# A change to a kernel

A Trainium2 kernel in raw Bass. Each change is traced through the code before it is run; then its result is given, and at the end why.

## The inputs

From the reference program:

~~~python
kernel_name = 'mk_adj_preln_d2_adj_r2_905e27'
~~~

The reference program's inputs, by name, type and shape:

~~~text
x: float32 [3327, 256]
adj: float32 [3327, 3327]
L0_gnn_W: float32 [256, 256]
L0_gnn_b: float32 [256]
L1_gnn_W1: float32 [256, 64]
L1_gnn_W2: float32 [64, 64]
L1_gnn_W3: float32 [256, 64]
L1_gnn_U1: float32 [2, 256, 256]
L1_gnn_U2: float32 [2, 256, 256]
L1_gnn_U3: float32 [2, 256, 256]
L1_gnn_gamma: float32 [256]
L1_gnn_beta: float32 [256]
~~~

## The kernel

This version passes the check below. Parts that the changes do not touch are left out, as marked.

~~~python
import concourse.bass as bass
from concourse import mybir
from contextlib import ExitStack
FP32 = mybir.dt.float32
BF16 = mybir.dt.bfloat16
FP16 = mybir.dt.float16
I32 = mybir.dt.int32
ALU = mybir.AluOpType
ACT = mybir.ActivationFunctionType
AX = mybir.AxisListType
P = 128
N = 3327
D = 256
DA = 64
DC = D // P
NT = (N + P - 1) // P
NP = NT * P
TAIL = N - (NT - 1) * P
EPS = 1e-5
NUCLEUS = 0.9
DMA = 16
BITS = float(1 << 23)
FIRST_T = (0.67657238, 1.78427799)
FIRST_MEAN = (-0.63995741, -0.94682075)
FIRST = (24.118, -122.116)
MEAN_LEAST = -30.0
# ... lines 27 to 30 left out
AIM = (9.1, 7.7)
POWER = 1.62
SCALAR_POWER = 1.032
SCALAR_AIM = 0.03
SETTLED = 19.2
CEILING = 1.0001
CLIMB = (1.01, 1.02, 1.05, 1.3, 3.0)
WAYS = 10
# ... lines 39 to 45 stand in the diff
LOGIT_CHUNKS = [(c, min(CHUNK, NP - c)) for c in range(0, NP, CHUNK)]
NL = len(LOGIT_CHUNKS)
LOGITS_EARLY = list(range(min(2, NL)))
LOGITS_LATE = list(range(min(2, NL), NL))
# ... lines 50 to 55 left out
def graph_layers(nc, x, adj, w0, b0, w1, w2, w3, u1, u2, u3, gamma, beta, out):
    ctx = ExitStack()
    with ctx:
        def sb(name, shape, dt=FP32):
            return ctx.enter_context(nc.sbuf_tensor(name, shape, dt))
# ... lines 61 to 67 left out
        xcur = sb("xcur", [P, NT, D])
        parts = sb("parts", [P, NT, 2, D], FP16)
        both = sb("both", [P, NT, 2, 2 * D], FP16)
        k_t = sb("k_t", [P, NP])
# ... lines 72 to 78 stand in the diff
        terms = scraps[:, 0:N]
        flags_row = scraps[0:1, 0:4 * P].bitcast(FP32)
        probs_t = sb("probs_t", [P, NP])
        q_stage = sb("q_stage", [P, P])
# ... lines 83 to 86 left out
        ht = [sb(f"ht{b}", [P, D]) for b in range(2)]
# ... lines 88 to 91 left out
        unused = turned[:, :].bitcast(mybir.dt.uint8)[:, 0:N]
# ... lines 93 to 108 left out
        rstd = sb("rstd", [P, NT])
        row_n = sb("row_n", [P, NT])
        col_n = sb("col_n", [P, NT])
        deg_inv = sb("deg_inv", [P, NT])
# ... lines 113 to 124 stand in the diff
        bias = acts[:, 1:2]
        signs = acts[:, 2:3]
        lack = acts[:, 3:4]
# ... lines 128 to 135 stand in the diff
        sides = sb("sides", [P, 4])
        which = sb("which", [P, 4], I32)
        reach = sb("reach", [P, 2])
        weight = sb("weight", [P, 1])
        goal = cells[:, 0:1]
        under = sb("under", [P, 1])
        settled = sb("settled", [P, 1], I32)
        ceiling = sb("ceiling", [P, 1])
# ... lines 144 to 148 left out
        sorted_e = sb("sorted_e", [P, PICKS])
        prefix = sb("prefix", [P, PICKS + 1])
        mass = prefix[:, 0:1]
        ranks = sb("ranks", [P, 8])
        past = spare[:, WAYS * 8 + 0 * PICKS:WAYS * 8 + 1 * PICKS]
        taken = spare[:, WAYS * 8 + 1 * PICKS:WAYS * 8 + 2 * PICKS]
        equal = rest[:, WAYS * 8 - 8:WAYS * 8]
        junk = spare[:, WAYS * 8 + 2 * PICKS:WAYS * 8 + 3 * PICKS]
        taken_sum = cells[:, 2:3]
        tied = cells[:, 3:4]
        crowded = cells[:, 4:5]
        astray = sb("astray", [P, 1])
        top8 = sorted_e[:, 0:8]
        csum = prefix[:, 0:9]
        keep8 = sorted_e[:, 8:16]
        pick = sorted_e[:, 16:24]
        least = cells[:, 5:6]
        real_row = sb("real_row", [P, 1])
        top = cells[:, 7:8]
        kept = cells[:, 6:7]
        below = sb("below", [P, 1])
# ... lines 170 to 176 stand in the diff
        flip_ps = bank[0:2]
        pv_ps = bank[2]
        s_ps = bank[3]
        x_in = sem("x_in")
# ... lines 181 to 217 left out
        logits_copied = [sem(f"logits_copied_{n}") for n in range(2)]
        expo_ready = [sem(f"expo_ready_{n}") for n in range(2)]
        probs_ready = [sem(f"probs_ready_{n}") for n in range(2)]
# ... lines 221 to 238 left out
        xa_ready = [sem(f"xa_ready_{n}") for n in range(2)]
# ... lines 240 to 265 left out
        V, A, G, T = nc.vector, nc.scalar, nc.gpsimd, nc.tensor
        def tiles_loop(eng, body):
            with eng.Fori(0, NT // 2 - 1) as i:
                for b in range(2):
                    body(i * 2 + b, i, b)
            for b in range(2):
                body(NT - 2 + b, NT // 2 - 1, b)
        def is_last(t):
            return isinstance(t, int) and t == NT - 1
# ... lines 275 to 286 left out
        def _(sp):
# ... lines 288 to 291 left out
            sp.dma_start(xcur[0:TAIL, NT - 1, :], x[(NT - 1) * P:N, :]).then_inc(x_in, DMA)
# ... lines 293 to 346 left out
            sp.dma_start(out[(NT - 1) * P:N, :], xcur[0:TAIL, NT - 1, :]).then_inc(out_done, DMA)
            sp.wait_ge(out_done, DMA * 3)
        @block.gpsimd
        def _(pool):
# ... lines 351 to 371 left out
            pool.nop().then_inc(consts_ready, 1)
            def load_adj(t, m, b):
                pool.wait_ge(adj_flipped, (t - 1) * NA + 8)
                pool.wait_ge(x_in, DMA * 2)
                if is_last(t):
                    G.memset(natural[b][:, :], 0.0)
                    pool.drain()
                    pool.dma_start(natural[b][0:TAIL, 0:N], adj[(NT - 1) * P:N, :]).then_inc(nat_in[b], DMA)
                else:
                    pool.dma_start(natural[b][:, 0:N], adj[bass.ds(t * P, P), :]).then_inc(nat_in[b], DMA)
            tiles_loop(pool, load_adj)
            pool.wait_ge(x1_stored, DMA)
            def low_parts(t, m, b):
                pool.wait_ge(fb_ready[0], t + 2)
                G.tensor_tensor(tile4(both, t, 1), xfb[:, :], tile4(both, t, 0), ALU.subtract).then_inc(lo_ready[0], 1)
            tiles_loop(pool, low_parts)
        @block.scalar
        def _(act):
            act.wait_ge(var_ready, 1)
            A.activation(rstd[:, :], var[:, :], ACT.Sqrt).then_inc(std_ready, 1)
            for half, (t0, t1) in enumerate(HALVES):
                act.wait_ge(h_made, half + 1)
                A.activation(parts[:, t0:t1, 0, :], x1_all[:, t0:t1, :], ACT.Copy).then_inc(high_made, 1)
            def convolve(t, m, b):
                act.wait_ge(s_stored[b], DMA * (m + 1))
                for g, (k0, n) in enumerate(ADJ_GROUPS):
                    if g % 2:
                        act.wait_ge(adj_flipped, t * NA + g + 9)
                        A.activation(flat(s_tile[b][:, k0:k0 + n, :]), flip_ps[1][:, :].bitcast(BF16)[:, 0:n * P],
                                          ACT.Copy).then_inc(adj_moved_s, 1)
                act.wait_ge(conv_done, t + 1)
                A.activation(y_tile[:, :], s_ps[:, 0:D], ACT.Copy)
                A.activation(row_n[:, bass.ds(t, 1)], s_ps[:, D:D + 1], ACT.Copy).then_inc(conv_out, 1)
                act.wait_ge(conv_turned, t + 1)
                A.activation(flat(xt[:, :, :]), pv_ps[:, 0:D], ACT.Copy).then_inc(conv_turned_out, 1)
            tiles_loop(act, convolve)
            act.wait_ge(var_ready, 2)
            A.activation(rstd[:, :], var[:, :], ACT.Sqrt).then_inc(std_ready, 1)
# ... lines 410 to 412 left out
            def raw_query_key(t, half, steps, outs):
# ... lines 414 to 416 left out
                A.activation(k_t[r0:r1, bass.ds(t * P, P)], flip_ps[0][r0:r1, P:2 * P], ACT.Copy).then_inc(outs, 1)
            def second_query(t, half, steps, outs):
# ... lines 419 to 421 left out
                A.activation(q_stage[r0:r1, :], flip_ps[0][r0:r1, 2 * P:3 * P], ACT.Copy).then_inc(outs, 1)
                act.wait_ge(outs, t * 2 + 4)
                act.dma_start(dram_tile(q_dram[half], t), q_stage[r0:r1, :]).then_inc(q_stored[half], DMA)
            def first_query_key(t, m, b):
                act.wait_ge(first_turned, t + 3)
                A.activation(flat(xt[:, :, :]), pv_ps[:, D:2 * D], ACT.Copy).then_inc(first_x, 1)
# ... lines 428 to 430 left out
            act.wait_ge(x1_stored, DMA)
            for s in range(2):
                act.drain()
# ... lines 434 to 467 stand in the diff
                        act.drain()
                def diffused(t):
                    act.wait_ge(s_done[s], t + 3)
# ... lines 471 to 474 left out
                    last = A.activation(xfb[:, D:2 * D], s_ps[:, 0:D] if s == 0 else s_ps[:, D:2 * D], ACT.Copy,
                                        scale=col_inv[:, bass.ds(t, 1)])
                    if s == 0:
                        act.drain()
                        last = A.activation(tile4(both, t, 0), xfb[:, :], ACT.Copy)
                    last.then_inc(fb_ready[s], 1)
                def step(t, m, b):
                    more = not (isinstance(t, int) and t >= NT - 2)
                    for g, (k0, n) in enumerate(P_GROUPS):
                        act.wait_ge(p_flipped[s], t * NG + g + 2)
                        A.activation(probs_t[:, k0 * P:(k0 + n) * P], flip_ps[g % 2][:, 0:n * P], ACT.Copy).then_inc(p_moved[s], 1)
                    if more:
                        exponentials(t + 2, b)
                        refine(b, 0)
# ... lines 489 to 495 stand in the diff
                    act.wait_ge(fb_turned[s], t + 2)
                    if s == 0:
                        act.wait_ge(xa_ready[0], t + 3)
                        act.dma_start(dram_tile(xa_dram, t), ht[b][:, :]).then_inc(xa_stored[0][b], DMA)
                    act.wait_ge(x_turned[s], t + 1)
                    A.activation(flat(xfbt[:, :, :]), flip_ps[1][:, :], ACT.Copy)
                    A.activation(flat(xt[:, :, :]), pv_ps[:, D:2 * D], ACT.Copy).then_inc(x_t_ready[s], 1)
                    if s == 0:
                        query_key(t, 1, qk_step[0], qk_out[0])
                    if not is_last(t):
                        diffused(t + 1)
                    act.wait_ge(y_done[s], t + 2)
                    if s == 0:
                        act.wait_ge(y_stored[0], DMA * (t + 1))
                        A.activation(y_tile[:, :], pv_ps[:, 0:D], ACT.Copy).then_inc(y_out[0], 1)
                        act.wait_ge(y_out[0], t + 2)
                        act.dma_start(dram_tile(y_dram, t), y_tile[:, :]).then_inc(y_stored[0], DMA)
                    else:
                        A.activation(tile3(y_all, t), pv_ps[:, 0:D], ACT.Copy).then_inc(y_out[1], 1)
# ... lines 515 to 521 left out
            A.activation(rstd[:, :], var[:, :], ACT.Sqrt).then_inc(std_ready, 1)
        @block.tensor
        def _(pe):
# ... lines 525 to 528 left out
            def turn_convolved(t):
                pe.wait_ge(conv_out, t + 2)
                pe.wait_ge(proj_out, t + 1)
                for c in range(DC):
                    last = T.transpose(pv_ps[:, c * P:(c + 1) * P], y_tile[:, c * P:(c + 1) * P], ident[:, :])
                last.then_inc(conv_turned, 1)
            def project(t):
                pe.wait_ge(conv_turned_out, t + 1)
                for c in range(DC):
                    last = T.matmul(pv_ps[:, D:2 * D], xt[:, c, :], w0_sb[:, c, :], start=(c == 0), stop=(c == DC - 1))
                last.then_inc(proj_done, 1)
            def convolve(t, m, b, first=False):
# ... lines 541 to 546 left out
                for g, (k0, n) in enumerate(ADJ_GROUPS):
                    pe.wait_ge(adj_moved_s if g % 2 else adj_moved_v, t * (NA // 2) + g // 2 + 1)
                    view = flip_ps[g % 2][:, :].bitcast(BF16)
                    for k in range(n):
                        last = T.transpose(view[:, k * P:(k + 1) * P], natural[b][:, (k0 + k) * P:(k0 + k + 1) * P],
                                           ident_bf[:, :])
                    last.then_inc(adj_flipped, 1)
# ... lines 554 to 558 left out
                for k in range(NT):
# ... lines 560 to 562 left out
                    last = T.matmul(s_ps[:, D:D + 1], s_tile[b][:, k, :], ones_bf[:, :], start=False, stop=(k == NT - 1),
                                    skip_group_check=True)
                last.then_inc(conv_done, 1)
# ... lines 566 to 572 left out
            T.matmul(lg[0][:, 0:NT], zeros_bf[:, :], zeros_bf[:, 0:NT], start=False, stop=True, skip_group_check=True).then_inc(cols_done, 1)
            def query_key(t, half, steps, outs):
                for c in range(DC):
                    T.matmul(flip_ps[0][0:DA, 0:P], w1_sb[:, c, :], xt[:, c, :], start=(c == 0), stop=(c == DC - 1))
                for c in range(DC):
                    last = T.matmul(flip_ps[0][:, P:2 * P], flat(w3_sb[:, c, :, :]), xt[:, c, :], start=(c == 0),
                                    stop=(c == DC - 1))
                last.then_inc(steps, 1)
                pe.wait_ge(outs, t * 2 + 3)
                T.matmul(flip_ps[0][:, 2 * P:3 * P], flat(w2_sb[:, :, :]), qraw[:, :], start=True, stop=True).then_inc(steps, 1)
            def first_query_key(t, m, b):
                pe.wait_ge(tile_ready, t + 1)
                pe.wait_ge(first_qk_out, t * 2 + 2)
                for c in range(DC):
                    last = T.transpose(pv_ps[:, D + c * P:D + (c + 1) * P], ht[b][:, c * P:(c + 1) * P], ident[:, :])
                last.then_inc(first_turned, 1)
# ... lines 589 to 593 left out
            for s in range(2):
                r0, r1 = DA * s, DA * (s + 1)
                def logits(t, b, uses, chunks):
                    pe.wait_ge(q_in[s][b], DMA * uses)
                    for c in chunks:
                        c0, w = LOGIT_CHUNKS[c]
                        pe.wait_ge(logits_used[s], t * NL + c + 1)
                        for c1 in range(0, w, 512):
                            n = min(512, w - c1)
                            last = T.matmul(lg[c % 2][:, c1:c1 + n], q_tile[b][r0:r1, :], k_t[r0:r1, c0 + c1:c0 + c1 + n],
                                            start=True, stop=True)
                        last.then_inc(logits_ready[s], 1)
                def diffuse(t, b, uses):
# ... lines 607 to 609 left out
                    for k in range(NT):
                        for part in range(2):
                            last = T.matmul(s_ps[:, 0:width], s_tile[b][:, k, :], src[:, k, part, :],
                                            start=(k == 0 and part == 0), stop=(k == NT - 1 and part == 1))
                    last.then_inc(s_done[s], 1)
                def step(t, m, b):
                    more = not (isinstance(t, int) and t >= NT - 2)
                    if more:
                        logits(t + 2, b, m + 2, LOGITS_EARLY)
                    pe.wait_ge(probs_ready[s], t + 1)
                    for g, (k0, n) in enumerate(P_GROUPS):
                        if g >= 2:
                            pe.wait_ge(p_moved[s], t * NG + g - 1)
                        for k in range(n):
                            last = T.transpose(flip_ps[g % 2][:, k * P:(k + 1) * P],
                                               window[:, (k0 + k) * P:(k0 + k + 1) * P], ident[:, :])
                        last.then_inc(p_flipped[s], 1)
                    if more:
                        logits(t + 2, b, m + 2, LOGITS_LATE)
                    pe.wait_ge(y_out[s], t + 1)
                    pe.wait_ge(p_moved[s], (t + 1) * NG)
                    for k in range(NT):
                        last = T.matmul(pv_ps[:, 0:D], probs_t[:, k * P:(k + 1) * P], xcur[:, k, :], start=(k == 0),
                                        stop=(k == NT - 1))
                    last.then_inc(pv_done[s], 1)
                    pe.wait_ge(fb_ready[s], t + 2)
                    for c in range(2 * DC):
                        last = T.transpose(flip_ps[1][:, c * P:(c + 1) * P], xfb[:, c * P:(c + 1) * P], ident[:, :])
                    last.then_inc(fb_turned[s], 1)
                    if not is_last(t):
                        diffuse(t + 1, 1 - b, m + 1 + b)
                    pe.wait_ge(xa_ready[s], t + 3)
                    for c in range(DC):
                        last = T.transpose(pv_ps[:, D + c * P:D + (c + 1) * P], ht[b][:, c * P:(c + 1) * P], ident[:, :])
                    last.then_inc(x_turned[s], 1)
                    pe.wait_ge(x_t_ready[s], t + 1)
                    if s == 0:
                        query_key(t, 1, qk_step[0], qk_out[0])
                    if s == 0:
                        T.matmul(pv_ps[:, 0:D], ident[:, :], tile3(xcur, t), start=True, stop=False)
                    else:
                        pe.wait_ge(y_loaded[1], DMA * (t + 1))
                        T.matmul(pv_ps[:, 0:D], ident[:, :], y_in[:, :], start=True, stop=False)
                    for j, turned_part in enumerate((xfbt[:, 0:DC, :], xfbt[:, DC:2 * DC, :], xt[:, :, :])):
                        for c in range(DC):
                            last = T.matmul(pv_ps[:, 0:D], turned_part[:, c, :], u_sb[:, j, c, :], start=False,
                                            stop=(j == 2 and c == DC - 1))
                    last.then_inc(y_done[s], 1)
                    if s == 0:
                        pe.wait_ge(qk_out[0], (t + 1) * 2 + 2)
# ... lines 660 to 669 left out
        def _(dve):
# ... lines 671 to 693 left out
            def stds(n):
                dve.nop().then_inc(var_ready, 1)
# ... lines 696 to 710 left out
            for half, (t0, t1) in enumerate(HALVES):
# ... lines 712 to 714 left out
                V.scalar_tensor_tensor(out=h, in0=h, scalar=0.0, in1=over_features(rstd, t0, t1), op0=ALU.max,
                                            op1=ALU.mult).then_inc(h_made, 1)
# ... lines 717 to 721 left out
            dve.nop().then_inc(h_ready, 1)
            dve.wait_ge(consts_ready, 1)
            dve.wait_ge(weights_in, DMA * 7)
            def convolve(t, m, b):
# ... lines 726 to 731 left out
                V.tensor_tensor(tile3(s_tile[b], t), tile3(s_tile[b], t), ident_bf[:, :], ALU.add).then_inc(s_made, 1)
                dve.wait_ge(proj_done, t + 1)
                V.scalar_tensor_tensor(out=tile3(x1_all, t), in0=b0_sb[:, :], scalar=row_n[:, bass.ds(t, 1)],
                                            in1=pv_ps[:, D:2 * D], op0=ALU.mult, op1=ALU.add).then_inc(proj_out, 1)
# ... lines 736 to 756 left out
            dve.nop().then_inc(x1_ready, 1)
            norm_stats(x1_all)
            stds(2)
            def second_norm(t, m, b):
                dve.wait_ge(first_turned, t + 1)
                normalised(ht[b][:, :], tile3(x1_all, t), t)
                rectified_parts(t, ht[b][:, :])
                V.tensor_copy(tile3(xcur, t), ht[b][:, :]).then_inc(tile_ready, 1)
# ... lines 765 to 791 stand in the diff
                    if s == 0:
# ... lines 793 to 816 stand in the diff
                    V.scalar_tensor_tensor(out=weight[:, :], in0=bracket[:, 2:3], scalar=AIM[s], in1=bracket[:, 1:2],
                                           op0=ALU.mult, op1=ALU.add)
                    dve.drain()
# ... lines 820 to 826 stand in the diff
                        V.tensor_tensor(flags, flags, real_row[:, :], ALU.mult)
                        dve.drain()
                    V.tensor_copy(odd[:, 0:1], flags)
                    dve.drain()
                    V.transpose(odd_t[:, :], odd[:, :])
                    dve.drain()
                    V.tensor_reduce(out=odd_q[:, :], in_=odd_t[:, :], axis=AX.X, op=ALU.max)
                    dve.drain()
                    for q in range(4):
                        V.tensor_copy(odd4[0:1, q:q + 1], odd_q[32 * q:32 * q + 1, :])
                    dve.drain()
                    V.tensor_reduce(out=odd_n[:, :], in_=odd4[:, :], axis=AX.X, op=ALU.max)
                    dve.drain()
# ... lines 840 to 846 stand in the diff
                    dve.drain()
                    V.tensor_reduce(out=least[:, :], in_=pick[:, :], axis=AX.X, op=ALU.add)
                    dve.drain()
                    V.scalar_tensor_tensor(out=pick[:, :], in0=keep8[:, :], scalar=-1.0, in1=pick[:, :],
                                           op0=ALU.add, op1=ALU.add)
                    V.tensor_tensor(mass, mass, least[:, :], ALU.add)
# ... lines 853 to 865 stand in the diff
                    dve.drain()
                    V.max(out=sorted_e[:, 0:8], in_=best)
                    dve.drain()
                    V.match_replace(out=rest[:, :], in_to_replace=sorted_e[:, 0:8], in_values=best, imm_value=-1.0)
                    dve.drain()
                    V.max(out=sorted_e[:, 8:16], in_=rest[:, :])
                    dve.drain()
                    V.match_replace(out=rest[:, :], in_to_replace=sorted_e[:, 8:16], in_values=rest[:, :], imm_value=-1.0)
                    dve.drain()
                    V.max(out=sorted_e[:, 16:24], in_=rest[:, :])
# ... lines 876 to 883 stand in the diff
                                           op0=ALU.mult, op1=ALU.max, accum_out=below[:, :])
                    V.scalar_tensor_tensor(out=astray[:, :], in0=past[:, 0:1], scalar=1.0, in1=past[:, PICKS - 1:PICKS],
                                           op0=ALU.add, op1=ALU.subtract)
                    dve.drain()
                    V.tensor_scalar(junk, taken, below[:, :], 0.0, ALU.is_equal, ALU.add, accum_out=tied[:, :])
                    V.tensor_scalar(rest[:, 0:WAYS], eighths, below[:, :], 0.0,
                                    ALU.is_gt, ALU.add, accum_out=crowded[:, :])
                    dve.drain()
                def flag(ties):
                    if not ties:
                        V.scalar_tensor_tensor(out=tied, in0=tied, scalar=crowded, in1=astray[:, :], op0=ALU.add, op1=ALU.add)
                    else:
                        V.tensor_scalar(equal, ranks[:, :], tied, below[:, :], ALU.is_lt, ALU.mult)
                        V.tensor_scalar(tied, tied, 8.0, crowded, ALU.is_gt, ALU.add)
                        dve.drain()
                        V.tensor_tensor(tied, tied, astray[:, :], ALU.add)
# ... lines 900 to 914 stand in the diff
                    V.tensor_scalar(which[:, 1:2], past[:, 0:1], 0.0, None, ALU.is_gt)
                    dve.drain()
# ... lines 917 to 949 stand in the diff
                            evaluate(b, r)
                    if s == 1:
                        settle(b)
                    dve.wait_ge(p_flipped[s], t * NG + 1)
                    rank(b)
                    flag(s == 1)
                    V.tensor_copy(astray[:, :], tied).then_inc(flags_ready[s], 1)
                    take(b, s == 1)
                    dve.wait_ge(flags_in[s], DMA * (t + 1))
                    V.tensor_reduce(out=odd_n[:, :], in_=flags_row[0:1, 0:TAIL if is_last(t) else P], axis=AX.X, op=ALU.max)
                    dve.drain()
                    left = dve.alloc_register(nc.get_next_instruction_name() + "_left")
                    dve.reg_load(left, odd_n[0:1, 0:1])
# ... lines 963 to 1000 stand in the diff
                    dve.wait_ge(first_qk_out, 2 * NT + 2)
                else:
                    dve.wait_ge(qk_out[0], 2 * NT + 2)
                V.tensor_reduce(out=k_sum[r0:r1], in_=k_t[r0:r1, 0:N], axis=AX.X, op=ALU.add)
                dve.drain()
                V.tensor_scalar(k_t[r0:r1, N:N + 1], k_sum[r0:r1], 1.0 / N, None, ALU.mult).then_inc(k_mean, 1)
# ... lines 1007 to 1013 stand in the diff
            tiles_loop(dve, lambda t, m, b: V.tensor_scalar(tile3(y_all, t), tile3(y_all, t), mean[:, bass.ds(t, 1)],
                                                            rstd[:, bass.ds(t, 1)], ALU.subtract, ALU.mult))
            dve.drain()
            dve.wait_ge(x1_in, DMA * 3)
            for t0, t1 in HALVES:
# ... lines 1019 to 1023 left out
                V.tensor_tensor(xcur[:, t0:t1, :], xcur[:, t0:t1, :], y, ALU.add).then_inc(y_norm, 1)
# ... lines 1025 to 1040 left out
~~~

## The check

Each version is built for the chip and then run in the instruction-level simulator with its race detector on. The run must end, and the outputs must be finite and agree with the reference within bounds. A version can fail by a data race, a semaphore race, a deadlock, NaN or inf, wrong values, a read of memory that it has not written, or a refusal by the build. The simulator fills memory that was never written with NaN and refuses most reads of bytes that still belong to an earlier tile. The race detector takes semaphore waits and drains, with what follows from them, as order. Queue order serves between TensorE's matmuls and transposes, except in the row-tile case below; on another engine it does not order a compute instruction's write after an earlier compute instruction's read, whatever the distance. It also counts as data races, when nothing orders them, two engines on one PSUM bank and 32-partition quadrant, reads included; two matmuls from different row tiles of one tiling mode into one bank and quadrant; and two Pool instructions in which different Q7 cores both read or both write the same 16 partitions, the cores being counted from each operand's start partition. A wait on an engine's compute instruction covers its earlier compute instructions. Most reads of SBUF or PSUM bytes last written under another tensor's name are refused, padding included.

## Change 1, to the kernel above

~~~diff
--- before.py
+++ after.py
@@ -39,7 +39,8 @@
 WAY = -(-N // WAYS)
 PICKS = 24
 TAKE = 3.0e38
-MARGIN = 14.0
+MARGIN = 10.0
+TRIES = 4.0
 OVER = 1.000001
 HALVES = ((0, NT // 2), (NT // 2, NT))
 CHUNK = 1024
@@ -72,7 +73,8 @@
         y_all = parts[:, :, :, :].rearrange("p t a d -> p (t a d)").bitcast(FP32).rearrange("p (t d) -> p t d", t=NT)
         x1_all = both[:, 0:NT // 2, :, :].rearrange("p t a d -> p (t a d)").bitcast(FP32).rearrange(
             "p (t d) -> p t d", t=NT)
-        expo = [sb(f"expo{b}", [P, NP]) for b in range(2)]
+        expo_all = sb("expo", [P, 2, NP])
+        expo = [expo_all[:, b, :] for b in range(2)]
         natural = [expo[b][:, 0:NP // 2].bitcast(BF16) for b in range(2)]
         window = sb("window", [P, NP + 8])
         scraps = sb("scraps", [P, NP], mybir.dt.uint8)
@@ -113,12 +115,17 @@
         row_inv = sb("row_inv", [P, NT])
         col_inv = sb("col_inv", [P, NT])
         maxes = sb("maxes", [P, NL])
-        neg_max = [sb(f"neg_max{b}", [P, 1]) for b in range(2)]
-        centre = [sb(f"centre{b}", [P, 1]) for b in range(2)]
-        total = [sb(f"total{b}", [P, 1]) for b in range(2)]
-        kept_inv = [sb(f"kept_inv{b}", [P, 1]) for b in range(2)]
-        target = [sb(f"target{b}", [P, 1]) for b in range(2)]
-        slack = [sb(f"slack{b}", [P, 1]) for b in range(2)]
+        neg_max_all = sb("neg_max", [P, 2])
+        neg_max = [neg_max_all[:, b:b + 1] for b in range(2)]
+        centre_all = sb("centre", [P, 2])
+        centre = [centre_all[:, b:b + 1] for b in range(2)]
+        kept_inv_all = sb("kept_inv", [P, 2])
+        kept_inv = [kept_inv_all[:, b:b + 1] for b in range(2)]
+        found = sb("found", [P, 2, 4])
+        first_cut = [found[:, b, 0:1] for b in range(2)]
+        total = [found[:, b, 1:2] for b in range(2)]
+        target = [found[:, b, 2:3] for b in range(2)]
+        slack = [found[:, b, 3:4] for b in range(2)]
         acts = sb("acts", [P, 8])
         cells = sb("cells", [P, 8])
         first = acts[:, 0:1]
@@ -128,8 +135,12 @@
         neg_count = acts[:, 4:5]
         side = acts[:, 5:6]
         step_by = acts[:, 6:7]
-        point = [sb(f"point{b}", [P, 2]) for b in range(2)]
-        cut = [point[b][:, 0:1] for b in range(2)]
+        mine = sb("mine", [P, 5])
+        point = mine[:, 0:2]
+        cut = mine[:, 0:1]
+        my_total = mine[:, 2:3]
+        my_target = mine[:, 3:4]
+        my_slack = mine[:, 4:5]
         bracket = sb("bracket", [P, 4])
         ends_t = sb("ends_t", [P, 4])
         ends_c = sb("ends_c", [P, 4])
@@ -170,7 +181,9 @@
         odd = sb("odd", [P, 32])
         odd_t = rest[:, 0:32]
         odd_q = sb("odd_q", [P, 1])
-        odd4 = sb("odd4", [1, 4])
+        odd4 = sb("odd4", [1, 8])
+        tries = odd4[0:1, 4:5]
+        again = odd4[0:1, 5:6].bitcast(I32)
         odd_n = sb("odd_n", [1, 1], I32)
         bank = [ctx.enter_context(nc.psum_tensor(f"bank{i}", [P, 512], FP32)) for i in range(4)]
         lg = [ctx.enter_context(nc.psum_tensor(f"lg{i}", [P, CHUNK], FP32)) for i in range(2)]
@@ -434,34 +447,34 @@
                 r0, r1 = DA * s, DA * (s + 1)
                 def exponentials(t, b):
                     act.wait_ge(logits_copied[s], t + 1)
-                    A.activation(expo[b][:, 0:N], expo[b][:, 0:N], ACT.Exp, bias=neg_max[b][:, :],
-                                 accum_out=total[b][:, :])
+                    A.activation(expo[b][:, 0:N], expo[b][:, 0:N], ACT.Exp, bias=neg_max[b],
+                                 accum_out=total[b])
                     act.drain()
-                    A.activation(first[:, :], total[b][:, :].bitcast(I32), ACT.Copy, scale=FIRST_T[s], bias=FIRST[s] * BITS)
-                    A.activation(slack[b][:, :], total[b][:, :], ACT.Copy, scale=1.0 - NUCLEUS)
-                    A.activation(target[b][:, :], total[b][:, :], ACT.Copy, scale=NUCLEUS)
+                    A.activation(first[:, :], total[b].bitcast(I32), ACT.Copy, scale=FIRST_T[s], bias=FIRST[s] * BITS)
+                    A.activation(slack[b], total[b], ACT.Copy, scale=1.0 - NUCLEUS)
+                    A.activation(target[b], total[b], ACT.Copy, scale=NUCLEUS)
                     act.drain()
-                    last = A.activation(cut[b].bitcast(I32), centre[b][:, :], ACT.Identity, scale=FIRST_MEAN[s] * BITS,
+                    last = A.activation(first_cut[b].bitcast(I32), centre[b], ACT.Identity, scale=FIRST_MEAN[s] * BITS,
                                         bias=first[:, :])
                     if EVALS_SCALAR[s] == 0:
                         last.then_inc(expo_ready[s], 1)
                     else:
-                        A.activation(bias[:, :], slack[b][:, :].bitcast(I32), ACT.Copy, scale=SCALAR_POWER,
+                        A.activation(bias[:, :], slack[b].bitcast(I32), ACT.Copy, scale=SCALAR_POWER,
                                      bias=SCALAR_POWER * (SCALAR_AIM * BITS - 256.0 * BITS))
                         act.drain()
                 def refine(b, r):
                     if r >= EVALS_SCALAR[s]:
                         return
-                    A.activation(unused, expo[b][:, 0:N], ACT.Sign, scale=-1.0, bias=cut[b], accum_out=signs[:, :])
+                    A.activation(unused, expo[b][:, 0:N], ACT.Sign, scale=-1.0, bias=first_cut[b], accum_out=signs[:, :])
                     act.drain()
-                    A.activation(unused, expo[b][:, 0:N], ACT.Relu, scale=-1.0, bias=cut[b], accum_out=lack[:, :])
+                    A.activation(unused, expo[b][:, 0:N], ACT.Relu, scale=-1.0, bias=first_cut[b], accum_out=lack[:, :])
                     A.activation(neg_count[:, :], signs[:, :], ACT.Copy, scale=-0.5, bias=-N / 2.0 - 0.25)
                     act.drain()
-                    A.activation(side[:, :], neg_count[:, :], ACT.Identity, scale=cut[b], bias=lack[:, :])
+                    A.activation(side[:, :], neg_count[:, :], ACT.Identity, scale=first_cut[b], bias=lack[:, :])
                     act.drain()
                     A.activation(step_by[:, :], side[:, :].bitcast(I32), ACT.Identity, scale=-SCALAR_POWER, bias=bias[:, :])
                     act.drain()
-                    last = A.activation(cut[b].bitcast(I32), cut[b].bitcast(I32), ACT.Identity, bias=step_by[:, :])
+                    last = A.activation(first_cut[b].bitcast(I32), first_cut[b].bitcast(I32), ACT.Identity, bias=step_by[:, :])
                     if r == EVALS_SCALAR[s] - 1:
                         last.then_inc(expo_ready[s], 1)
                     else:
@@ -489,7 +502,7 @@
                     act.wait_ge(pv_done[s], t + 1)
                     if s == 0:
                         act.wait_ge(xa_stored[0][b], DMA * (m + 1))
-                    A.activation(ht[b][:, :], pv_ps[:, 0:D], ACT.Copy, scale=kept_inv[b][:, :]).then_inc(xa_ready[s], 1)
+                    A.activation(ht[b][:, :], pv_ps[:, 0:D], ACT.Copy, scale=kept_inv[b]).then_inc(xa_ready[s], 1)
                     if more:
                         refine(b, 1)
                     act.drain()
@@ -765,27 +778,37 @@
             tiles_loop(dve, second_norm)
             dve.drain()
             dve.nop().then_inc(second_ready, 1)
+            def exps(b, c0, c1):
+                if isinstance(b, int):
+                    return expo_all[:, b, c0:c1]
+                return expo_all[:, bass.ds(b, 1), c0:c1].rearrange("p a n -> p (a n)")
+            def of_two(buf, b):
+                return buf[:, b:b + 1] if isinstance(b, int) else buf[:, bass.ds(b, 1)]
+            def found_of(b, c0, c1):
+                if isinstance(b, int):
+                    return found[:, b, c0:c1]
+                return found[:, bass.ds(b, 1), c0:c1].rearrange("p a n -> p (a n)")
             for s in range(2):
                 def copy_logits(t, b, chunks):
                     for c in chunks:
                         c0, w = LOGIT_CHUNKS[c]
                         dve.wait_ge(logits_ready[s], t * NL + c + 1)
-                        V.tensor_scalar(expo[b][:, c0:c0 + w], lg[c % 2][:, 0:w], 1.0, None, ALU.mult, ALU.max,
+                        V.tensor_scalar(exps(b, c0, c0 + w), lg[c % 2][:, 0:w], 1.0, None, ALU.mult, ALU.max,
                                              accum_out=maxes[:, c:c + 1]).then_inc(logits_used[s], 1)
                     if NL - 1 not in chunks:
                         return
                     dve.drain()
                     V.tensor_reduce(out=top[:, :], in_=maxes[:, :], axis=AX.X, op=ALU.max)
                     dve.drain()
-                    V.tensor_scalar(centre[b][:, :], expo[b][:, N:N + 1], top[:, :], MEAN_LEAST, ALU.subtract, ALU.max)
-                    V.tensor_scalar(neg_max[b][:, :], top[:, :], -1.0, None, ALU.mult).then_inc(logits_copied[s], 1)
+                    V.tensor_scalar(of_two(centre_all, b), exps(b, N, N + 1), top[:, :], MEAN_LEAST, ALU.subtract, ALU.max)
+                    V.tensor_scalar(of_two(neg_max_all, b), top[:, :], -1.0, None, ALU.mult).then_inc(logits_copied[s], 1)
                 def mass_under(b, out):
-                    V.scalar_tensor_tensor(out=out, in0=expo[b][:, 0:N], scalar=cut[b], in1=expo[b][:, 0:N],
+                    V.scalar_tensor_tensor(out=out, in0=exps(b, 0, N), scalar=cut, in1=exps(b, 0, N),
                                            op0=ALU.is_lt, op1=ALU.mult, accum_out=under[:, :])
                 def evaluate(b, r):
-                    V.tensor_scalar(goal, cut[b], AIM[s], slack[b][:, :], ALU.mult, ALU.add)
+                    V.tensor_scalar(goal, cut, AIM[s], my_slack, ALU.mult, ALU.add)
                     if s == 1 and r == 0:
-                        V.scalar_tensor_tensor(out=bracket[:, :], in0=ends_t[:, :], scalar=total[b][:, :], in1=ends_c[:, :],
+                        V.scalar_tensor_tensor(out=bracket[:, :], in0=ends_t[:, :], scalar=my_total, in1=ends_c[:, :],
                                                op0=ALU.mult, op1=ALU.add)
                     mass_under(b, terms)
                     dve.drain()
@@ -793,24 +816,24 @@
                         V.scalar_tensor_tensor(out=weight[:, :], in0=under[:, :].bitcast(I32), scalar=float(UNDER_LEAST),
                                                in1=goal.bitcast(I32), op0=ALU.max, op1=ALU.subtract)
                         dve.drain()
-                        V.scalar_tensor_tensor(out=cut[b].bitcast(I32), in0=weight[:, :], scalar=-POWER, in1=cut[b].bitcast(I32),
+                        V.scalar_tensor_tensor(out=cut.bitcast(I32), in0=weight[:, :], scalar=-POWER, in1=cut.bitcast(I32),
                                                op0=ALU.mult, op1=ALU.add)
                         dve.drain()
                         return
-                    V.tensor_tensor(point[b][:, 1:2], under[:, :], goal, ALU.subtract)
-                    dve.drain()
-                    V.tensor_scalar(which[:, :], sides[:, :], point[b][:, 1:2], 0.0, ALU.mult, ALU.is_gt)
+                    V.tensor_tensor(point[:, 1:2], under[:, :], goal, ALU.subtract)
+                    dve.drain()
+                    V.tensor_scalar(which[:, :], sides[:, :], point[:, 1:2], 0.0, ALU.mult, ALU.is_gt)
                     dve.drain()
                     V.copy_predicated(bracket[:, :].rearrange("p (a d) -> p a d", a=2),
                                       which[:, :].rearrange("p (a d) -> p a d", a=2),
-                                      point[b][:, :].rearrange("p (a d) -> p a d", a=1).broadcast_to([P, 2, 2]))
+                                      point.rearrange("p (a d) -> p a d", a=1).broadcast_to([P, 2, 2]))
                     dve.drain()
                     V.tensor_tensor(reach[:, :], bracket[:, 2:4], bracket[:, 0:2], ALU.subtract)
                     dve.drain()
                     V.reciprocal(weight[:, :], reach[:, 1:2])
                     V.tensor_tensor(reach[:, 0:1], reach[:, 0:1], bracket[:, 3:4], ALU.mult)
                     dve.drain()
-                    V.scalar_tensor_tensor(out=cut[b], in0=weight[:, :], scalar=reach[:, 0:1], in1=bracket[:, 0:1],
+                    V.scalar_tensor_tensor(out=cut, in0=weight[:, :], scalar=reach[:, 0:1], in1=bracket[:, 0:1],
                                            op0=ALU.mult, op1=ALU.add)
                     dve.drain()
                 def settle(b):
@@ -820,7 +843,7 @@
                     V.scalar_tensor_tensor(out=settled[:, :], in0=bracket[:, 0:1], scalar=SETTLED, in1=weight[:, :],
                                            op0=ALU.mult, op1=ALU.is_ge)
                     dve.drain()
-                    V.copy_predicated(cut[b], settled[:, :], bracket[:, 2:3])
+                    V.copy_predicated(cut, settled[:, :], bracket[:, 2:3])
                     dve.drain()
                 def find_odd(flags, t):
                     if is_last(t):
@@ -840,7 +863,7 @@
                 def keep_flags(b):
                     V.tensor_tensor_scan(csum[:, 1:9], top8[:, :], top8[:, :], mass, ALU.add, ALU.max)
                     dve.drain()
-                    V.tensor_scalar(keep8[:, :], csum[:, 0:8], target[b][:, :], None, ALU.is_lt)
+                    V.tensor_scalar(keep8[:, :], csum[:, 0:8], my_target, None, ALU.is_lt)
                     dve.drain()
                 def take_picked(b, t):
                     V.tensor_tensor(pick[:, :], top8[:, :], keep8[:, :], ALU.mult)
@@ -853,13 +876,13 @@
                     dve.drain()
                     V.match_replace(out=window[:, :], in_to_replace=pick[:, :], in_values=window[:, :],
                                     imm_value=-1.0)
-                    V.tensor_tensor(below[:, :], mass, target[b][:, :], ALU.is_lt)
+                    V.tensor_tensor(below[:, :], mass, my_target, ALU.is_lt)
                     dve.drain()
                     find_odd(below[:, :], t)
                 def rank(b):
                     mass_under(b, window[:, 0:N])
                     dve.drain()
-                    V.scalar_tensor_tensor(out=mass, in0=under[:, :], scalar=-1.0, in1=total[b][:, :], op0=ALU.mult,
+                    V.scalar_tensor_tensor(out=mass, in0=under[:, :], scalar=-1.0, in1=my_total, op0=ALU.mult,
                                            op1=ALU.add)
                     for w in range(WAYS):
                         V.max(out=best[:, w * 8:(w + 1) * 8], in_=window[:, w * WAY:(w + 1) * WAY])
@@ -876,8 +899,8 @@
                     dve.drain()
                     V.tensor_tensor_scan(prefix[:, 1:PICKS + 1], sorted_e[:, :], sorted_e[:, :], mass, ALU.add, ALU.max)
                     dve.drain()
-                    V.tensor_scalar(past, prefix[:, 0:PICKS], target[b][:, :], None, ALU.is_ge)
-                    V.scalar_tensor_tensor(out=taken, in0=prefix[:, 0:PICKS], scalar=target[b][:, :], in1=sorted_e[:, :],
+                    V.tensor_scalar(past, prefix[:, 0:PICKS], my_target, None, ALU.is_ge)
+                    V.scalar_tensor_tensor(out=taken, in0=prefix[:, 0:PICKS], scalar=my_target, in1=sorted_e[:, :],
                                            op0=ALU.is_lt, op1=ALU.mult, accum_out=taken_sum[:, :])
                     dve.drain()
                     V.tensor_tensor_reduce(out=junk, in0=past, in1=sorted_e[:, :], scale=1.0, scalar=0.0,
@@ -900,15 +923,15 @@
                     dve.drain()
                 def take(b, ties):
                     if ties:
-                        V.match_replace(out=window[:, 0:N], in_to_replace=equal, in_values=expo[b][:, 0:N], imm_value=TAKE)
+                        V.match_replace(out=window[:, 0:N], in_to_replace=equal, in_values=exps(b, 0, N), imm_value=TAKE)
                         dve.drain()
-                    V.scalar_tensor_tensor(out=window[:, 0:N], in0=window[:, 0:N] if ties else expo[b][:, 0:N],
-                                           scalar=below[:, :], in1=expo[b][:, 0:N], op0=ALU.is_gt, op1=ALU.mult)
+                    V.scalar_tensor_tensor(out=window[:, 0:N], in0=window[:, 0:N] if ties else exps(b, 0, N),
+                                           scalar=below[:, :], in1=exps(b, 0, N), op0=ALU.is_gt, op1=ALU.mult)
                     V.tensor_tensor(kept[:, :], taken_sum[:, :], mass, ALU.add)
                 def move_cut(b):
-                    V.tensor_scalar(cut[b], cut[b], CEILING, None, ALU.min)
-                    dve.drain()
-                    V.tensor_scalar(weight[:, :], cut[b], MARGIN, slack[b][:, :], ALU.mult, ALU.add)
+                    V.tensor_scalar(cut, cut, CEILING, None, ALU.min)
+                    dve.drain()
+                    V.tensor_scalar(weight[:, :], cut, MARGIN, my_slack, ALU.mult, ALU.add)
                     V.tensor_scalar(under[:, :], under[:, :], 1e-30, None, ALU.max)
                     V.tensor_reduce(out=reach[:, 0:1], in_=eighths, axis=AX.X, op=ALU.max)
                     V.tensor_scalar(which[:, 0:1], crowded, 0.0, None, ALU.is_gt)
@@ -917,33 +940,38 @@
                     V.reciprocal(under[:, :], under[:, :])
                     V.tensor_scalar(reach[:, 0:1], reach[:, 0:1], sorted_e[:, PICKS - 1:PICKS], OVER, ALU.max, ALU.mult)
                     dve.drain()
-                    V.tensor_scalar(reach[:, 1:2], weight[:, :], under[:, :], cut[b], ALU.mult, ALU.mult)
+                    V.tensor_scalar(reach[:, 1:2], weight[:, :], under[:, :], cut, ALU.mult, ALU.mult)
                     dve.drain()
                     V.tensor_scalar(reach[:, 1:2], reach[:, 1:2], CEILING, None, ALU.min)
-                    V.copy_predicated(cut[b], which[:, 0:1], reach[:, 0:1])
-                    dve.drain()
-                    V.copy_predicated(cut[b], which[:, 1:2], reach[:, 1:2])
+                    V.copy_predicated(cut, which[:, 0:1], reach[:, 0:1])
+                    dve.drain()
+                    V.copy_predicated(cut, which[:, 1:2], reach[:, 1:2])
                     dve.drain()
                 def climb(b):
                     for grow in CLIMB:
                         mass_under(b, terms)
                         dve.drain()
-                        V.tensor_scalar(weight[:, :], under[:, :], slack[b][:, :], grow - 1.0, ALU.is_le, ALU.mult)
+                        V.tensor_scalar(weight[:, :], under[:, :], my_slack, grow - 1.0, ALU.is_le, ALU.mult)
                         dve.drain()
-                        V.scalar_tensor_tensor(out=cut[b], in0=weight[:, :], scalar=cut[b], in1=cut[b], op0=ALU.mult,
+                        V.scalar_tensor_tensor(out=cut, in0=weight[:, :], scalar=cut, in1=cut, op0=ALU.mult,
                                                op1=ALU.add)
                         dve.drain()
                     mass_under(b, terms)
                     dve.drain()
-                    V.tensor_scalar(settled[:, :], under[:, :], slack[b][:, :], None, ALU.is_le)
-                    dve.drain()
-                    V.copy_predicated(cut[b], settled[:, :], ceiling[:, :])
+                    V.tensor_scalar(settled[:, :], under[:, :], my_slack, None, ALU.is_le)
+                    dve.drain()
+                    V.copy_predicated(cut, settled[:, :], ceiling[:, :])
                     dve.drain()
                 def step(t, m, b):
                     dve.wait_ge(expo_ready[s], t + 1)
+                    V.tensor_copy(cut, found_of(b, 0, 1))
+                    V.tensor_copy(mine[:, 2:5], found_of(b, 1, 4))
+                    if is_last(t):
+                        dve.drain()
                     for r in range(EVALS[s] + 1):
                         if r == 0 and not is_last(t):
                             copy_logits(t + 1, 1 - b, LOGITS_EARLY)
+                            dve.drain()
                         if r == LATE_AT[s] and not is_last(t) and LOGITS_LATE:
                             copy_logits(t + 1, 1 - b, LOGITS_LATE)
                         if r < EVALS[s]:
@@ -963,38 +991,43 @@
                     with dve.If(dve.snap(left) < 1):
                         dve.nop()
                     with dve.Else():
-                        move_cut(b)
-                        rank(b)
-                        flag(True)
-                        take(b, True)
-                        find_odd(tied, t)
-                        dve.reg_load(left, odd_n[0:1, 0:1])
-                    dve.end_ifs()
-                    with dve.If(dve.snap(left) < 1):
-                        dve.nop()
-                    with dve.Else():
-                        climb(b)
-                        mass_under(b, window[:, 0:N])
-                        dve.drain()
-                        V.scalar_tensor_tensor(out=mass, in0=under[:, :], scalar=-1.0, in1=total[b][:, :], op0=ALU.mult,
-                                               op1=ALU.add)
-                        dve.drain()
-                        V.tensor_tensor(below[:, :], mass, target[b][:, :], ALU.is_lt)
-                        dve.drain()
-                        find_odd(below[:, :], t)
+                        V.memset(tries, TRIES)
+                        with dve.While(left):
+                            move_cut(b)
+                            rank(b)
+                            flag(True)
+                            take(b, True)
+                            find_odd(tied, t)
+                            V.tensor_scalar(tries, tries, -1.0, None, ALU.add)
+                            dve.drain()
+                            V.scalar_tensor_tensor(out=again, in0=tries, scalar=0.0, in1=odd_n[:, :], op0=ALU.is_gt,
+                                                   op1=ALU.mult)
+                            dve.drain()
+                            dve.reg_load(left, again)
                         dve.reg_load(left, odd_n[0:1, 0:1])
                         with dve.While(left):
-                            V.max(out=top8[:, :], in_=window[:, 0:N])
+                            climb(b)
+                            mass_under(b, window[:, 0:N])
                             dve.drain()
-                            keep_flags(b)
-                            take_picked(b, t)
+                            V.scalar_tensor_tensor(out=mass, in0=under[:, :], scalar=-1.0, in1=my_total, op0=ALU.mult,
+                                                   op1=ALU.add)
+                            dve.drain()
+                            V.tensor_tensor(below[:, :], mass, my_target, ALU.is_lt)
+                            dve.drain()
+                            find_odd(below[:, :], t)
                             dve.reg_load(left, odd_n[0:1, 0:1])
-                        V.scalar_tensor_tensor(out=window[:, 0:N], in0=window[:, 0:N], scalar=0.0, in1=expo[b][:, 0:N],
-                                               op0=ALU.max, op1=ALU.subtract, accum_out=kept[:, :])
-                        dve.drain()
+                            with dve.While(left):
+                                V.max(out=top8[:, :], in_=window[:, 0:N])
+                                dve.drain()
+                                keep_flags(b)
+                                take_picked(b, t)
+                                dve.reg_load(left, odd_n[0:1, 0:1])
+                            V.scalar_tensor_tensor(out=window[:, 0:N], in0=window[:, 0:N], scalar=0.0, in1=exps(b, 0, N),
+                                                   op0=ALU.max, op1=ALU.subtract, accum_out=kept[:, :])
+                            dve.drain()
                     dve.end_ifs()
                     dve.wait_ge(xa_ready[s], t + 1)
-                    V.reciprocal(kept_inv[b][:, :], kept[:, :]).then_inc(probs_ready[s], 1)
+                    V.reciprocal(of_two(kept_inv_all, b), kept[:, :]).then_inc(probs_ready[s], 1)
                     dve.drain()
                 r0, r1 = DA * s, DA * (s + 1)
                 if s == 0:
@@ -1007,7 +1040,11 @@
                 if s == 1:
                     dve.wait_ge(p_flipped[0], NT * NG + 1)
                 copy_logits(0, 0, LOGITS_EARLY + LOGITS_LATE)
-                tiles_loop(dve, step)
+                with dve.Fori(0, NT // 2 - 1) as i:
+                    with dve.Fori(0, 2) as b:
+                        step(i * 2 + b, i, b)
+                for b in range(2):
+                    step(NT - 2 + b, NT // 2 - 1, b)
             dve.wait_ge(y_out[1], NT + 1)
             norm_stats(y_all)
             stds(3)
~~~

### Trace

1. Diff inventory, in order.
 - Constants: `MARGIN` goes from 14 to 10, and `TRIES = 4.0` is new.
 - `expo` becomes two views of one `expo_all` [P, 2, NP]; `natural` rests on those views.
 - `neg_max`, `centre` and `kept_inv` become columns of [P, 2] tensors. `found` [P, 2, 4] holds first_cut, total, target and slack per parity.
 - `point`/`cut` become one private `mine` [P, 5], with `my_total`, `my_target`, `my_slack`.
 - `odd4` goes from [1, 4] to [1, 8]; `tries` is column 4 and `again` is column 5 as I32.
 - ScalarE: `cut[b]` becomes `first_cut[b]`.
 - VectorE: helpers `exps`, `of_two`, `found_of`; `step` copies `found` into `mine`; the fallback becomes nested `While` loops.
 - The step driver becomes a nested `Fori` with a register `b`, and two unrolled tail steps.

2. Sizes. N = 3327 gives NT = 26, NP = 3328 and TAIL = 127. `expo_all` takes the same 2 x 13312 bytes as before. `natural` takes 1664 fp32, which is 3328 bf16, as needed. The small tensors grow by tens of bytes. Slice starts are multiples of 4 bytes.

3. Does ScalarE overwrite `found[:, b]` while VectorE still reads it? Step t waits `expo_ready[s] >= t + 1`, then copies `found_of(b, 0, 1)` and `found_of(b, 1, 4)`. ScalarE rewrites that row in `exponentials(t + 2, b)`, after `act.wait_ge(logits_copied[s], t + 3)`. `copy_logits(0, ...)` gives count 1 and step t gives t + 2, so count t + 3 comes from step t + 1, whose increment follows step t's copies. For t = 0, 11 and 23 the waited values are 3, 14 and 26, issued in steps 1, 12 and 24. Ordered.

4. Is `mine` complete and in the right order? `found` columns 1, 2, 3 are total, target, slack; `mine` columns 2, 3, 4 are `my_total`, `my_target`, `my_slack`. Column 1 is written by `V.tensor_tensor(point[:, 1:2], ...)` before it is read. The copies are followed by a drain: for the last t the `if is_last(t)` drain, otherwise the new `dve.drain()` after the early `copy_logits`. Step t's earlier reads of `mine` precede the closing `dve.drain()`. No stale read and no write over a pending read.

5. Do the merged [P, 2] buffers race? Step t writes `neg_max` and `centre` column 1 - b for t + 1. ScalarE's last reader of that column was `exponentials(t - 1)`, which precedes the `expo_ready` count t + 1 that step t awaited. `kept_inv` column b is written after `xa_ready[s] >= t + 1`; ScalarE step t - 2 makes that count, since PE awaits t + 3 for step t. The increment sits on the activation that reads `kept_inv[b]`. Different columns are different bytes, so merging adds no overlap.

6. Loop indices. `Fori(0, 12)` by `Fori(0, 2)` gives t = 0 to 23, then the Python loop gives 24 and 25. `1 - b` reaches `exps` and `of_two` as an expression and selects the other parity; the unrolled steps use integers. `expo_all[:, bass.ds(b, 1), c0:c1]` merged over a unit dimension keeps dim 0 as the partitions, as the Trainium skill's SBUF page requires. At t = 24, `copy_logits(25, 1)` runs; at 25 none. The counts agree.

7. The `odd4` widening. Who writes its eight columns? `find_odd` writes `V.tensor_copy(odd4[0:1, q:q + 1], odd_q[32 * q:32 * q + 1, :])` for q = 0 to 3. `V.memset(tries, TRIES)` writes column 4. `again` writes column 5, but only after the first `find_odd(tied, t)` of the loop. Columns 6 and 7 have no writer in any printed line.

8. Who reads them? The unchanged line in `find_odd` is `V.tensor_reduce(out=odd_n[:, :], in_=odd4[:, :], axis=AX.X, op=ALU.max)`. It lies between the hunks, so it keeps `[:, :]`, which was four written columns and is now eight. On the first trip through the fallback it reads columns 0-3 (flags), 4 (4.0), 5 (not yet written), 6 and 7 (never written). The simulator holds NaN there.

9. Could the read be harmless in value? Even with the unwritten columns ignored, column 4 makes `odd_n` at least 4, 3, 2, 1 on successive trips, so the early exit is lost. After four trips `tries` is 0 and `again` is 0, so `climb` runs whether needed or not. With a large positive value left in columns 6 and 7, `odd_n` does not mean "odd rows left" at all, and `While(left)` may not end. The unwritten read precedes either effect.

10. Is the branch entered? `left` is loaded from the maximum of `flags_row`. `find_odd` is called only in the `Else`, so if no row in 2 x 26 tiles raises a flag, the line never runs. A flag needs a tie at `s == 0`, at least eight candidates in one of ten ways, a 24-pick window that misses the cut, or too many ties. With 3327 rows for each `s` and 24 picks over ten ways, at least one flagged row is plausible, and the reworked retry path suggests so. No printed line proves it.

11. Other new instructions in the loop. `tries` is decremented in place, drained, and combined with `odd_n` into `again` with a drain before `reg_load`. All operands start on partition 0 in SBUF, legal for VectorE. `left` is reloaded from `odd_n` between the loops. These close.

12. Weighing. The buffer split, the `found` copies and the register parity hold up. The one fault is the `odd4[:, :]` reduction over columns 5 to 7 before anything writes them, certain on any run that enters the fallback and met at its first `find_odd`. Expected: failure as a read of never-written memory; a run with no flagged row would pass.

Verdict before the run: it reads memory that it has not written, or goes out of bounds (chance of passing: 17 in 100).

### Result

The version read memory that it had not written, or went out of bounds.

~~~text
RuntimeError: Attempt to read data for sbuf tensor odd4 (id: 67) accessed memory that's partially uninitialized
~~~

## Trying a fix

Step 8 found this fault: the message's `odd4` is the tensor that the change widened to eight columns, and "partially uninitialized" fits columns 5 to 7 in the `odd4[:, :]` reduction. The repair must limit that reduction to the four flag columns; clearing `odd4` would leave `tries` in the maximum.

~~~diff
--- before.py
+++ after.py
@@ -859,5 +859,5 @@
                         V.tensor_copy(odd4[0:1, q:q + 1], odd_q[32 * q:32 * q + 1, :])
                     dve.drain()
-                    V.tensor_reduce(out=odd_n[:, :], in_=odd4[:, :], axis=AX.X, op=ALU.max)
+                    V.tensor_reduce(out=odd_n[:, :], in_=odd4[0:1, 0:4], axis=AX.X, op=ALU.max)
                     dve.drain()
                 def keep_flags(b):
~~~

The reduction now reads only columns 0 to 3, all written and drained just before it, so `odd_n` is again the flag maximum and `again` stops the retries at zero flags or after four trips. No space or count changes. The remaining risk is in what the first fault hid: the nested `While` loops, `reg_load` from `again`, the smaller `MARGIN` and the register-indexed steps. Their printed order and drains hold, so a pass is likely. Chance of passing: 84 in 100.

The patched version passed the check.

The pass confirms that narrowing the reduction to `odd4[0:1, 0:4]` is enough for this check, with the register-indexed steps left as changed. It cures the fault, adds no order and gives up no part of the change. Narrowing the slice was not the only repair, as "must" above has it: by the code, `tries` and `again` in a tensor of their own, with `odd4` back at four columns, would remove the same fault. That was not run. It does not show how many retries ran, or whether the climb was entered. The patched version was not run on a chip.

## Why change 1 failed

The deciding rule is the check's: a VectorE instruction may not read SBUF memory that the kernel has not written. Before the change the width of four protected the unchanged line, since `[:, :]` then meant exactly the four flag columns that the loop over `q` writes.

By the code a chip is exposed too: leftover bytes in columns 6 and 7 enter the maximum that `dve.While(left)` tests, and a large positive value there would keep the inner loop running. That is not run.

The trace in hindsight. The verdict before the run was right. Steps 7 and 8 decided it, by listing the writers of all eight columns against the unchanged `odd4[:, :]`.

Step 9's second fault, the counter entering the maximum, is absent from the patched version, whose slice stops at column 3.

Step 10 left open whether any row raises a flag, and its account of crowding rested on `eighths`, whose definition is left out. The failing run settles that doubt: the fallback was entered. That run stopped at this read, so it could not confirm steps 3 to 6. The pass of the patched version agrees with them, and with the register parity that steps 6 and 12 accept, for the paths and inputs that the check ran.

To carry over. When a scratch tensor is widened to house new scalars, look for unchanged whole-tensor reads such as `[:, :]`: they now take in the new columns, both those not yet written and those holding unrelated values.
